# A change to a kernel

A Trainium2 kernel in raw Bass. Each change is traced through the code before it is run; then its result is given, and at the end why.

## The inputs

The reference program's inputs, by name, type and shape:

~~~text
L0_attn_hidden_states: float32 [32, 256, 128]
L0_attn_x_proj_mu: float32 [128]
L0_attn_xl_w1: float32 [32, 128]
L0_attn_xl_w2: float32 [160, 32]
L0_attn_xl_b2: float32 [160]
L0_attn_x_out_w: float32 [128, 160]
L0_attn_x_bias: float32 [5, 128]
L0_attn_r_w: float32 [64, 128]
L0_attn_w_w1: float32 [64, 128]
L0_attn_w_w2: float32 [64, 64]
L0_attn_w_b: float32 [64]
L0_attn_k_w: float32 [64, 128]
L0_attn_v_w: float32 [128, 128]
L0_attn_g_w: float32 [128, 128]
L0_attn_bonus: float32 [4, 16]
L0_attn_gn_weight: float32 [128]
L0_attn_gn_bias: float32 [128]
L0_attn_o_w: float32 [128, 128]
L0_ffn_router_w: float32 [128, 16]
L0_ffn_expert_bias: float32 [16]
L0_ffn_shared_w1: float32 [1, 128, 512]
L0_ffn_shared_b1: float32 [1, 512]
L0_ffn_shared_w2: float32 [1, 512, 128]
L0_ffn_shared_b2: float32 [1, 128]
L0_ffn_routed_w1: float32 [16, 128, 512]
L0_ffn_routed_b1: float32 [16, 512]
L0_ffn_routed_w2: float32 [16, 512, 128]
L0_ffn_routed_b2: float32 [16, 128]
~~~

## The kernel

This version passes the check below. Parts that the changes do not touch are left out, as marked.

~~~python
import numpy as np
import concourse.bass as bass
from concourse import mybir
from contextlib import ExitStack
SEQS, T, C = 32, 256, 128
NH, DK, DV = 4, 16, 32
HK, HV = NH * DK, NH * DV
RANK, NMIX = 32, 5
GATE = 64
N = SEQS * T
EXPERTS, TOPK, HIDDEN = 16, 2, 512
HC = HIDDEN // 128
EPS = 1e-5
UB = 2
UT = UB * T
UNITS = SEQS // UB
TILES = UT // 128
L = 32
NC = T // L
HALVES = [2, 4, 8, 16]
# ... lines 21 to 31 stand in the diff
MIX_R, MIX_W, MIX_K, MIX_V, MIX_G = range(NMIX)
# ... lines 33 to 39 stand in the diff
        "r_w": (C, HK), "k_w": (C, HK), "w_w1": (C, GATE), "w_w2": (UB * GATE, HK), "v_w": (C, HV), "g_w": (C, HV),
        "ident": (128, 128), "near": (128, L), "token_no": (128, TILES * TOPK),
        "o_w": (HV, C), "before": (128, 128), "ones": (128, 128), "router_w": (C, L),
        "expert_no": (128, EXPERTS), "region": (128, EXPERTS),
        "shared_b2": (128, C), "shared_w1": (C, HIDDEN), "shared_w2": (128, HIDDEN)}
# ... lines 45 to 47 left out
    MAT_COLS += _c
FIRST_COLS, EARLY_COLS = MAT_AT["x_out_a"], MAT_AT["o_w"]
def build(nc, hidden, hidden_t, mats_dram, cols_dram, masks_dram, w1_dram, w2_dram, b2_dram, out):
    f32, u32, i32 = mybir.dt.float32, mybir.dt.uint32, mybir.dt.int32
# ... lines 52 to 58 stand in the diff
    with ctx:
        def sb(name, shape, dt=f32):
            return ctx.enter_context(nc.sbuf_tensor(name, shape, dt))
        def pb(name, shape, dt=f32):
            return ctx.enter_context(nc.psum_tensor(name, shape, dt))
        sems = {}
        def sem(name):
            if name not in sems:
                sems[name] = ctx.enter_context(nc.semaphore(name))
            return sems[name]
        mats = sb("mats", [128, MAT_COLS])
        cols = sb("cols", [128, len(COLS)])
# ... lines 71 to 73 left out
        def mat(name):
            r, c = MATS[name]
            return mats[0:r, MAT_AT[name]:MAT_AT[name] + c]
        def col(name, rows=128):
            return cols[0:rows, COL[name]:COL[name] + 1]
# ... lines 79 to 82 left out
        delta = sb("delta", [128, UB, T])
        adapt0 = sb("adapt0", [UB * 2 * RANK, T])
        adapt1a = sb("adapt1a", [128, UT])
        adapt1b = sb("adapt1b", [RANK, UT])
# ... lines 87 to 94 stand in the diff
        K, tot1 = [K_both[:, i, :] for i in range(2)], two("tot1", [128, T])
        R_near, K_near = sb("R_near", [128, NC, NH, L]), sb("K_near", [128, T])
        w1_sb = sb("w1_sb", [128, EXPERTS, HIDDEN + HC])
        w1_flat = w1_sb[:, :, :].rearrange("p e n -> p (e n)")
# ... lines 99 to 112 left out
        o_sq = sb("o_sq", [128, UT // DV, DV + 1])
# ... lines 114 to 120 left out
        rows_both = two("rows", [128, TOPK, TILES, ROW])
        rows = [[rows_both[p][:, k, :, :] for p in range(2)] for k in range(TOPK)]
# ... lines 123 to 130 left out
        chosen = sb("chosen", [128, TILES, TOPK, EXPERTS])
# ... lines 132 to 135 left out
        place_of = sb("place_of", [128, TILES, TOPK, EXPERTS])
        slot_f = sb("slot_f", [128, TILES, TOPK])
        slot = two("slot", [128, TILES, TOPK], u32)
        hide_both = sb("hide", [128, 2, HC, ST])
        hide = [hide_both[:, i, :, :] for i in range(2)]
        hid = hide_both[:, :, :, :].rearrange("p i c t -> p (i c t)").rearrange("p (c t) -> p c t", t=UT)
# ... lines 142 to 148 stand in the diff
        tiles_to = sb("tiles_to", [128, EXPERTS])
# ... lines 150 to 164 stand in the diff
                for i in range(w.shape[1] // UROW)]
        F_RING = 4
        f_z = [hid[:, i, :] for i in range(F_RING)]
        f_out = [norm_work[:, i, :].rearrange("p (n c) -> p n c", c=C) for i in range(F_RING)]
# ... lines 169 to 175 left out
        psB = pb("psB", [128, 4, 512])
        psO = pb("psO", [128, UB, 512])
        O0, O1 = psO[:, 0, :], psO[:, 1, :]
        P0, P1 = psP
# ... lines 180 to 183 left out
        def before(eng, name, u, back=1):
# ... lines 185 to 192 left out
        f_ps = [P0, P1, *(psB[:, i, :] for i in range(4)), O0, O1]
        block = ctx.enter_context(nc.Block())
        @block.sync
        def _(sp):
            sp.dma_start(mats[:, 0:FIRST_COLS], mats_dram[:, 0:FIRST_COLS]).then_inc(sem("first_weights"), 16)
            sp.dma_start(cols[:, :], cols_dram).then_inc(sem("first_weights"), 16)
            sp.dma_start(mats[:, FIRST_COLS:EARLY_COLS], mats_dram[:, FIRST_COLS:EARLY_COLS]).then_inc(sem("weights"), 16)
            def load_h(u):
                for n in range(NMIX):
                    before(sp, f"mixed{n}", u, 2)
                sp.dma_start(hT[u % 2][:, :, 1:T + 1], hidden_t[:, u * UB:(u + 1) * UB, :]).then_inc(sem(f"h_in{u % 2}"), 16)
            def load_res(u):
                before(sp, "z", u)
                sp.dma_start(h_res[:, :, :], hid_v[:, u * TILES:(u + 1) * TILES, :]).then_inc(sem("h_res_in"), 16)
            sp.dma_start(masks[:, :, :], masks_dram).then_inc(sem("masks_in"), 16)
            sp.dma_start(mats[:, EARLY_COLS:MAT_COLS], mats_dram[:, EARLY_COLS:MAT_COLS]).then_inc(sem("late_weights"), 16)
            load_res(0)
            load_h(1)
# ... lines 211 to 217 stand in the diff
                if u + 1 < UNITS:
                    load_h(u + 1)
                sp.dma_start(w2_sb[:, u:u + 1, :, :], w2_dram[:, u:u + 1, :, :]).then_inc(sem("expert_weights"), 16)
                load_res(u - 1)
# ... lines 222 to 225 left out
            sp.dma_start(w2_sb[:, 0:2, :, :], w2_dram[:, 0:2, :, :]).then_inc(sem("expert_weights"), 16)
            def load_w1(e0, e1):
                sp.dma_start(w1_sb[:, e0:e1, :], w1_dram[e0:e1, :, :].rearrange("e p n -> p e n")).then_inc(sem("w1_in"), 16)
            at = lambda n: n // (HIDDEN + HC)
            load_w1(-(-(2 * VD + 4 * UT) // (HIDDEN + HC)), EXPERTS)
            done(sp, "o_ps", UNITS - 2)
            done(sp, "kv_ps", UNITS - 2)
            load_w1(0, at(VD))
            done(sp, "o_ps", UNITS - 1)
            load_w1(at(VD), at(2 * VD))
            done(sp, "attn_ps", UNITS - 1)
            load_w1(at(2 * VD), -(-(2 * VD + 4 * UT) // (HIDDEN + HC)))
            sp.wait_ge(sem("padded"), (EXPERTS + 1) * 16)
# ... lines 239 to 259 stand in the diff
                before(sp, "f_sum_ps", 2 * q + 1, 2 * len(back))
                sp.dma_start(back[q % len(back)], back_v[:, 2 * q * TILES:2 * (q + 1) * TILES, :]).then_inc(sem(f"back_in{q % len(back)}"), 16)
            def f_store(u):
                done(sp, "f_out", u)
                sp.dma_start(out_v[:, u * TILES:(u + 1) * TILES, :], f_out[u % F_RING]).then_inc(sem(f"stored{u % F_RING}"), 16)
            for u in range(UNITS):
                f_store(u)
            for i in range(F_RING):
                sp.wait_ge(sem(f"stored{i}"), UNITS // F_RING * 16)
        @block.tensor
        def _(pe):
            mm = nc.tensor.matmul
            pe.wait_ge(sem("first_weights"), 32)
            def by_seq(ps, w, x):
                pe.nop(nofuse=True)
                for b in range(UB):
                    i = mm(ps[64 * b:64 * b + 64, 0:T], w, x[:, b, :], start=True, stop=True)
                return i
            def mix(ps, n):
                if n < 4:
                    w, a = mat("x_out_a")[32 * n:32 * n + 32, :], adapt1a[32 * n:32 * n + 32, :]
# ... lines 281 to 283 left out
                mm(ps, w, a, start=True, stop=True, **kw).then_inc(sem(f"mix_ps{n}"))
# ... lines 285 to 316 left out
            def a_decay_hid(u):
                done(pe, f"mixed{MIX_W}", u)
                by_seq(P0, mat("w_w1"), mixed[0]).then_inc(sem("decay_hid_ps"))
            def a_r(u):
                done(pe, f"mixed{MIX_R}", u)
                by_seq(P1, mat("r_w"), mixed[1]).then_inc(sem("r_ps"))
# ... lines 323 to 335 left out
            def a_k(u):
                done(pe, f"mixed{MIX_K}", u)
                by_seq(P0, mat("k_w"), mixed[0]).then_inc(sem("k_ps"))
# ... lines 339 to 349 left out
            def a_g(u):
                done(pe, f"mixed{MIX_G}", u)
                mm(P1, mat("g_w"), flat(mixed[0]), start=True, stop=True).then_inc(sem("g_ps"))
# ... lines 353 to 386 left out
                    last = nc.tensor.transpose(psB[:, 0, c2 * 128:(c2 + 1) * 128], K[u % 2][:, c2 * 128:(c2 + 1) * 128], mat("ident"))
# ... lines 388 to 429 left out
            def c_turn(u):
                done(pe, "x1", u)
                for j in range(TILES):
                    last = nc.tensor.transpose(O0[:, j * 128:(j + 1) * 128], rows[0][u % 2][:, j, 0:C], mat("ident"))
                last.then_inc(sem("x1T_ps"))
            def c_logits(u):
# ... lines 436 to 438 left out
                for q in range(4):
                    last = mm(O0[32 * q:32 * q + 32, 0:TILES * L].rearrange("p (n t) -> p n t", t=L), mat("router_w"), x[:, q, :, :],
                              start=True, stop=True, tile_position=(0, 32 * q))
                last.then_inc(sem("logits_ps"))
            def c_place(u):
                done(pe, "seen", u)
                ps = O0[:, 64:64 + TILES * EXPERTS].rearrange("p (n e) -> p n e", e=EXPERTS)
                mm(ps, mat("before"), either[:, :, 1:TILES + 1].rearrange("p e n -> p n e"), start=True, stop=False)
                mm(ps, mat("ones"), seen[:, :, 0:TILES].rearrange("p e n -> p n e"), start=False, stop=True).then_inc(sem("place_ps"))
                if u == UNITS - 1:
                    done(pe, "place", u)
                    pe.nop(nofuse=True)
                    mm(O0[:, 0:EXPERTS], mat("ones"), seen[:, :, TILES], start=True, stop=True).then_inc(sem("counts_ps"))
# ... lines 452 to 458 stand in the diff
                    table_turn()
                if c == 0:
                    done(pe, "x1T", u)
# ... lines 462 to 465 left out
                mm(O1, mat("shared_w1")[:, c * 128:(c + 1) * 128], x1T[u % 2][:, :], start=True, stop=True).then_inc(sem(f"hid_ps{c}"))
            def f_down(u, half):
                if half == 0:
                    done(pe, "hid3", u)
                for j in range(2 * half, 2 * half + 2):
                    for c in range(HC):
                        last = mm(O1[:, j * 128:(j + 1) * 128], hid[:, c, j * 128:(j + 1) * 128],
                                  mat("shared_w2")[:, c * 128:(c + 1) * 128], start=(c == 0), stop=(c == HC - 1))
# ... lines 474 to 505 left out
                at(4, a_w)
            pipeline(body)
            def keep_on(ps, n):
# ... lines 509 to 537 stand in the diff
            pe.wait_ge(sem("expert_weights"), (UNITS - 1) * 16)
# ... lines 539 to 556 stand in the diff
                if u % 2 == 0:
                    pe.wait_ge(sem(f"back_in{q % len(back)}"), (q // len(back) + 1) * 16)
                before(pe, "f_z", u, len(f_ps))
                pe.nop(nofuse=True)
                to, b = f_ps[u % len(f_ps)].rearrange("p (n c) -> p n c", c=C), back[q % len(back)][:, u % 2 * TILES:(u % 2 + 1) * TILES, :]
                mm(to, mat("ident"), b[:, :, 0:C], start=True, stop=False)
                mm(to, mat("ident"), b[:, :, C:2 * C], start=False, stop=True).then_inc(sem("f_sum_ps"))
            keep_on(P0, 10)
# ... lines 565 to 567 left out
        def _(act):
            A = nc.scalar.activation
# ... lines 570 to 572 left out
            def a_adapt0(u):
# ... lines 574 to 576 left out
                A(adapt0[:, :], P1[:, 0:T], ACT.Tanh).then_inc(sem("adapt0"))
            def a_adapt1a(u):
# ... lines 579 to 581 left out
                A(unflat(adapt1a[:, :]), psP_both[:, :, 0:T], ACT.Tanh, bias=col("xl_b2a")).then_inc(sem("adapt1a"))
            def a_adapt1b(u):
# ... lines 584 to 586 left out
                A(unflat(adapt1b[:, :]), psP_both[0:RANK, :, T:2 * T], ACT.Tanh, bias=col("xl_b2b", RANK)).then_inc(sem("adapt1b"))
            def a_decay_hid(u):
# ... lines 589 to 591 left out
                A(decay_hid[:, :], P0[:, 0:T], ACT.Tanh).then_inc(sem("decay_hid"))
# ... lines 593 to 600 left out
            def a_r_near(u):
# ... lines 602 to 607 left out
                A(near[:, :, 0], raw[:, :, 0], ACT.Copy, scale=col("bonus")).then_inc(sem("r_near"))
            def a_w(u):
# ... lines 610 to 612 left out
                A(exp_w[:, :], P0[:, 0:T], ACT.Exp, bias=col("w_b")).then_inc(sem("exp_w"))
            def a_decay(u):
# ... lines 615 to 617 left out
                A(tot1[u % 2][:, :], exp_w[:, :], ACT.Exp, scale=-1.0).then_inc(sem("decay"))
            def a_k(u):
# ... lines 620 to 622 left out
                A(K[u % 2][:, :], P0[:, 0:T], ACT.Copy).then_inc(sem("k_done"))
            def a_k_near(u):
# ... lines 625 to 629 left out
                A(near[:, :, 1], raw[:, :, 1], ACT.Copy, scale=col("bonus")).then_inc(sem("k_near"))
# ... lines 631 to 639 left out
            def a_g(u):
# ... lines 641 to 643 left out
                A(gate[u % 2][:, :], P1, ACT.Tanh, scale=0.5).then_inc(sem("gate_tanh"))
# ... lines 645 to 653 left out
            def b_chunk_decay(u):
# ... lines 655 to 657 left out
                A(chunk_decay[:, :, 1:NC], tot["32"][:, 1:NC].unsqueeze(1).broadcast_to([128, DV, NC - 1]), ACT.Copy).then_inc(sem("chunk_decay"))
            def b_o(u):
# ... lines 660 to 662 left out
                A(o_sb[u % 2][:, :].rearrange("p (b n) -> p b n", b=UB), psB[:, 2:4, 0:T], ACT.Copy).then_inc(sem("o_sb"))
            def c_sq(u):
# ... lines 665 to 667 left out
                A(o_sq[:, :, 0:DV], o_sb[u % 2][:, :].rearrange("p (n v) -> p n v", v=DV), ACT.Square, scale=DV ** -0.5).then_inc(sem("o_sq"))
            def c_aff(u):
# ... lines 670 to 672 left out
                A(O0, o_turned, ACT.Identity, bias=col("gn_b"), scale=col("gn_w")).then_inc(sem("o_aff"))
            def scattered(u, back):
                if u >= back:
                    act.wait_ge(sem(f"scattered{u % 2}"), ((u - back) // 2 + 1) * TILES * TOPK * 16)
# ... lines 677 to 684 left out
            def c_rows1(u):
                done(act, "x1", u)
                A(rows[1][u % 2][:, :, 0:C], rows[0][u % 2][:, :, 0:C], ACT.Copy).then_inc(sem("rows1"))
            def c_x1T(u):
# ... lines 689 to 691 left out
                A(x1T[u % 2][:, :], O0, ACT.Copy).then_inc(sem("x1T"))
            def c_logits(u):
# ... lines 694 to 696 left out
                A(logits_T[:, :], O0[:, 0:TILES * L], ACT.Identity, bias=col("router_b")).then_inc(sem("logits_T"))
            def c_top_exp(u):
                done(act, "top_gap", u)
                A(top_exp[:, :], top_gap[:, :], ACT.Exp).then_inc(sem("top_exp"))
            def f_hid(u, c):
# ... lines 702 to 704 left out
                A(hid[:, c, :], O1, ACT.Relu, bias=col(f"shared_b1_{c}")).then_inc(sem(f"hid{c}"))
            def body(at):
# ... lines 707 to 727 left out
                at(2, a_k_near)
                at(2, a_decay)
                at(-1, c_top_exp)
# ... lines 731 to 742 stand in the diff
                act.wait_ge(sem("e_y"), j + 1)
# ... lines 744 to 757 stand in the diff
                done(act, "f_shift", u)
                if u >= F_RING:
                    act.wait_ge(sem(f"stored{i}"), u // F_RING * 16)
                act.nop(nofuse=True)
                for j in range(TILES):
                    last = A(f_out[i][:, j, :], f_z[i][:, j * C:(j + 1) * C], ACT.Identity,
                             bias=f_shift[i][:, j:j + 1], scale=f_rstd[i][:, j:j + 1])
# ... lines 765 to 768 left out
        def _(pool):
            G = nc.gpsimd
            G.memset(chunk_decay[:, :, 0], 0.0)
            G.memset(minus_half[:, :], -0.5)
            G.memset(o_sq[:, :, DV], EPS)
            for p in range(2):
                last = G.memset(hT[p][:, :, 0:1], 0.0)
            last.then_inc(sem("hT_edge"))
            G.memset(either[:, :, 0], 0.0)
            G.memset(running[:, :, 0], 0.0)
            G.memset(running[:, :, 1:TILES + 1], 1.0)
            G.memset(k_tok[:, :, :, :], 0.0)
            G.memset(ones_row[:, :], 1.0)
            for p in range(2):
                G.memset(rows_both[p][:, :, :, :], 0.0)
            G.memset(pad_rows[:, :, :], 0.0)
            G.memset(v_flat[0], 0.0)
# ... lines 786 to 792 stand in the diff
            def b_step(u, i):
                m, m2, w = lv[i], lv[i + 1], 2 ** i
                pairs = (tot1[u % 2] if i == 0 else tot[m])[:, :].rearrange("p (n two) -> p n two", two=2)
# ... lines 796 to 805 left out
                G.tensor_tensor(tot[m2][:, :], pairs[:, :, 0], pairs[:, :, 1], ALU.mult)
                k_left = K[u % 2][:, :].rearrange("p (n two w) -> p n two w", two=2, w=w)[:, :, 0, :]
                G.tensor_tensor(k_left, k_left, pairs[:, :, 1].unsqueeze(2).broadcast_to([128, T // (2 * w), w]), ALU.mult)
# ... lines 809 to 820 left out
            def c_o_rstd(u):
# ... lines 822 to 824 left out
                G.tensor_tensor(o_rstd[:, :], o_var[:, :], minus_half[:, :], ALU.pow).then_inc(sem("o_rstd"))
            def c_rstd(u):
# ... lines 827 to 829 left out
                G.tensor_tensor(z_rstd[:, :], z_std[:, :], minus_half[:, 0:TILES], ALU.pow).then_inc(sem("z_rstd"))
# ... lines 831 to 850 left out
            def e_scatter(j, i):
                pool.wait_ge(sem("e_yw"), j + 1)
                pool.nop(nofuse=True)
                for s in range(SUB):
                    G.indirect_dma_start(back_dram[:, :], bass.IndirectOffsetOnAxis(row_in[i][:, s, AT_DEST:AT_DEST + 1].bitcast(u32), 0),
                                         yw[i][:, s, :], None, bounds_check=TRASH - 1, oob_is_err=False).then_inc(sem(f"e_back{i // 2}"), 16)
# ... lines 857 to 861 left out
            def f_scales(u):
# ... lines 863 to 866 left out
                G.tensor_scalar(f_var[i][:, :], f_moments[i][:, :, 1], EPS, None, ALU.add).then_inc(sem("var_eps"))
                done(pool, "var_eps", u)
                G.tensor_tensor(f_rstd[i][:, :], f_var[i][:, :], minus_half[:, 0:TILES], ALU.pow).then_inc(sem("f_rstd"))
# ... lines 870 to 872 left out
        def _(dve):
            V = nc.vector
            dve.wait_ge(sem("first_weights"), 32)
            V.tensor_scalar(xl_prev[:, :], mat("xl_w1"), col("x_mu"), None, ALU.mult).then_inc(sem("xl_parts"))
            dve.wait_ge(sem("xl_parts"), 1)
            V.tensor_tensor(xl_cur[:, :], mat("xl_w1"), xl_prev[:, :], ALU.subtract).then_inc(sem("xl_parts"))
            dve.wait_ge(sem("weights"), 16)
            v_wt = mat("v_w").rearrange("p (h v) -> p h v", v=DV)
            V.tensor_reduce(v_mean[:, :], v_wt, AX.X, ALU.add).then_inc(sem("v_mean"))
            dve.wait_ge(sem("v_mean"), 1)
            V.tensor_scalar(v_mean[:, :], v_mean[:, :], 1.0 / DV, None, ALU.mult).then_inc(sem("v_mean"))
            dve.wait_ge(sem("v_mean"), 2)
            V.tensor_tensor(v_wc[:, :, :], v_wt, v_mean[:, :].unsqueeze(2).broadcast_to([C, NH, DV]), ALU.subtract).then_inc(sem("v_wc"))
# ... lines 886 to 894 left out
            def a_mul(u, n):
# ... lines 896 to 899 left out
                V.scalar_tensor_tensor(ps, ps, col(f"x_bias{n}"), delta[:, :, :], ALU.add, ALU.mult).then_inc(sem(f"mul{n}"))
            def a_add(u, n):
# ... lines 902 to 909 left out
                V.tensor_tensor(mixed[MIX_BUF[n]][:, :, :], unflat(psP[MIX_BANK[n]]), hT[u % 2][:, :, 1:T + 1], ALU.add).then_inc(sem(f"mixed{n}"))
            def a_gate(u):
                done(dve, "gate_tanh", u)
                V.scalar_tensor_tensor(gate[u % 2][:, :], gate[u % 2][:, :], 1.0, P1, ALU.add, ALU.mult).then_inc(sem("gate"))
            def b_pair(u, j):
                done(dve, f"level_ps{j}", u)
                to = pair[:, :, :, :, :].rearrange("p b c h t -> p b (c h t)")
                if j == 0:
# ... lines 918 to 920 left out
                    V.tensor_tensor(to.rearrange("p b (x t) -> p b x t", t=L), psB[:, 0:2, 0:2 * NH * L].rearrange("p b (x t) -> p b x t", t=L),
                                    m, ALU.mult).then_inc(sem("pair0"))
# ... lines 923 to 933 left out
            def b_state(u):
# ... lines 935 to 938 left out
                V.tensor_tensor_scan(state[:, :, :].rearrange("p v c -> p (v c)"), chunk_decay[:, :, :].rearrange("p v c -> p (v c)"),
                                     psB[:, 1, 0:DV * NC], 0.0, ALU.mult, ALU.add).then_inc(sem("state"))
            heads = lambda t: t.rearrange("p (n v) -> p n v", v=DV)
            def c_var(u):
# ... lines 943 to 945 left out
                V.tensor_reduce(o_var[:, :], o_sq[:, :, :], AX.X, ALU.add).then_inc(sem("o_var"))
            def c_norm(u):
# ... lines 948 to 950 left out
                V.tensor_tensor(heads(o_norm), heads(o_sb[u % 2][:, :]), o_rstd[:, :].unsqueeze(2).broadcast_to([128, UT // DV, DV]),
                                ALU.mult).then_inc(sem("o_norm"))
# ... lines 953 to 957 left out
            def c_gated(u):
# ... lines 959 to 961 left out
                V.scalar_tensor_tensor(o_gated[:, :], O0, 0.5, gate[u % 2][:, :], ALU.mult, ALU.mult).then_inc(sem("o_gated"))
            def c_z(u):
# ... lines 964 to 967 left out
                V.tensor_tensor(flat(z[:, :, :]), O0, flat(h_res[:, :, :]), ALU.add).then_inc(sem("z"))
            def c_bn(u):
# ... lines 970 to 980 left out
                V.tensor_scalar(z_std[:, :], moments[:, :, 1], EPS, None, ALU.add).then_inc(sem("z_var"))
            def c_shift(u):
                done(dve, "z_rstd", u)
                V.scalar_tensor_tensor(z_shift[:, :], moments[:, :, 0], -1.0, z_rstd[:, :], ALU.mult, ALU.mult).then_inc(sem("z_shift"))
            def scattered(u, back):
                if u >= back:
                    dve.wait_ge(sem(f"scattered{u % 2}"), ((u - back) // 2 + 1) * TILES * TOPK * 16)
# ... lines 988 to 1008 left out
            def c_chosen(u):
# ... lines 1010 to 1012 left out
                V.tensor_tensor(chosen[:, :, :, :], top_idx[:, :, 0:TOPK].unsqueeze(3).broadcast_to([128, TILES, TOPK, EXPERTS]),
                                mat("expert_no").unsqueeze(1).unsqueeze(1).broadcast_to([128, TILES, TOPK, EXPERTS]),
                                ALU.is_equal).then_inc(sem("top_steps"))
                topped(u, "chosen")
                V.tensor_tensor(either[:, :, 1:TILES + 1].rearrange("p e n -> p n e"), chosen[:, :, 0, :], chosen[:, :, 1, :], ALU.add).then_inc(sem("top_steps"))
            def c_seen(u):
                topped(u, "either")
                V.tensor_tensor_scan(seen[:, :, :].rearrange("p e n -> p (e n)"), running[:, :, :].rearrange("p e n -> p (e n)"),
                                     either[:, :, :].rearrange("p e n -> p (e n)"), 0.0, ALU.mult, ALU.add).then_inc(sem("seen"))
            def c_place(u):
                done(dve, "place_ps", u)
                V.tensor_tensor(place[:, :, :], O0[:, 64:64 + TILES * EXPERTS].rearrange("p (n e) -> p n e", e=EXPERTS),
                                mat("region").unsqueeze(1).broadcast_to([128, TILES, EXPERTS]), ALU.add).then_inc(sem("place"))
                V.tensor_copy(either[:, :, 0], seen[:, :, TILES])
            def make_table():
                step = [0]
                def link(ins):
                    step[0] += 1
                    ins.then_inc(sem("table_step"))
                    dve.wait_ge(sem("table_step"), step[0])
# ... lines 1033 to 1055 stand in the diff
                                ALU.mult).then_inc(sem("slot_steps"))
                done(dve, "top_exp", u)
                V.tensor_scalar(top_sum[:, :], top_exp[:, :], 1.0, None, ALU.add).then_inc(sem("slot_steps"))
                slotted(u, "place_of")
                V.tensor_reduce(slot_f[:, :, :], place_of[:, :, :, :], AX.X, ALU.add).then_inc(sem("slot_steps"))
# ... lines 1061 to 1063 left out
                if u >= 2:
                    V.tensor_scalar(dests[u % 2], dests[u % 2], float(2 * TOPK * UT), None, ALU.add)
# ... lines 1066 to 1068 left out
                V.tensor_tensor(rows[1][u % 2][:, :, AT_W], rows[0][u % 2][:, :, AT_W], top_exp[:, :], ALU.mult).then_inc(sem("slots"))
                if u == UNITS - 1:
                    make_table()
            def f_base(u):
# ... lines 1073 to 1075 left out
                V.tensor_tensor(base_out[:, u * TILES:(u + 1) * TILES, :], O1.rearrange("p (n c) -> p n c", c=C),
                                rows[0][u % 2][:, :, 0:C], ALU.add).then_inc(sem("base_out"))
# ... lines 1078 to 1109 left out
                at(2, a_add, MIX_R)
            pipeline(body)
            dve.wait_ge(sem("tile_table"), 1)
            dve.wait_ge(sem("b2_ready"), 1)
# ... lines 1114 to 1149 stand in the diff
                before(dve, "f_out", u, F_RING)
                dve.nop(nofuse=True)
                V.tensor_tensor(f_z[i], f_ps[u % len(f_ps)], base_out[:, u * TILES:(u + 1) * TILES, :].rearrange("p n c -> p (n c)"),
                                ALU.add).then_inc(sem("f_z"))
# ... lines 1154 to 1165 left out
            def f_scale(u):
# ... lines 1167 to 1170 left out
                V.scalar_tensor_tensor(f_shift[i][:, :], f_moments[i][:, :, 0], -1.0, f_rstd[i][:, :], ALU.mult, ALU.mult).then_inc(sem("f_shift"))
# ... lines 1172 to 1177 left out
def pack(i):
    m = np.zeros((128, MAT_COLS), np.float32)
    def put(name, a):
        r, c = MATS[name]
        m[:r, MAT_AT[name]:MAT_AT[name] + c] = a
    g = lambda n: np.asarray(i["L0_attn_" + n])
    f = lambda n: np.asarray(i["L0_ffn_" + n])
    put("xl_w1", np.tile(g("xl_w1").T, (1, 2)))
    put("xl_w2", np.tile(g("xl_w2").T, (UB * 2, 1)))
    put("x_out_a", g("x_out_w").T[:128])
    put("x_out_b", g("x_out_w").T[128:])
    for n in ("r_w", "k_w", "w_w1", "v_w", "g_w", "o_w"):
        put(n, g(n).T)
    put("w_w2", np.tile(g("w_w2").T, (UB, 1)))
    p = np.arange(128)
    put("ident", np.eye(128, dtype=np.float32))
    s, t = p[:, None] % L, np.arange(L)[None, :]
    put("near", ((s == t) | ((s % 2 == 0) & (t == s + 1))).astype(np.float32))
    put("before", (p[:, None] < p[None, :]).astype(np.float32))
# ... lines 1197 to 1203 stand in the diff
    put("shared_w1", f("shared_w1")[0])
    put("shared_w2", f("shared_w2")[0].reshape(HC, 128, C).transpose(1, 0, 2).reshape(128, HIDDEN))
    c = np.zeros((128, len(COLS)), np.float32)
    def putc(name, a):
        c[:len(a), COL[name]] = a
    putc("x_mu", g("x_proj_mu"))
    putc("xl_b2a", g("xl_b2")[:128])
    putc("xl_b2b", g("xl_b2")[128:])
    for n in range(NMIX):
        putc(f"x_bias{n}", g("x_bias")[n])
    putc("router_b", np.tile(np.pad(f("expert_bias"), (0, L - EXPERTS)), 4))
    putc("w_b", np.tile(g("w_b"), UB))
# ... lines 1216 to 1223 stand in the diff
        putc(f"shared_b1_{h}", f("shared_b1")[0][h * 128:(h + 1) * 128])
    right = np.arange(L // 2)[None, :]
    masks = np.stack([((s // w) % 2 == 0) & (s // (2 * w) == right // w) for w in HALVES], 1)
    masks = np.tile(masks, (1, 1, 2 * NH)).astype(np.uint32)
    b1 = f("routed_b1").reshape(EXPERTS, HC, 128).transpose(0, 2, 1)
    w1 = np.ascontiguousarray(np.concatenate([f("routed_w1"), b1], axis=2))
    w2 = np.ascontiguousarray(f("routed_w2").reshape(EXPERTS, HC, 128, C).transpose(2, 0, 1, 3))
    b2 = np.ascontiguousarray(np.broadcast_to(f("routed_b2"), (128, EXPERTS, C)))
    return {"in_mats": m, "in_cols": c, "in_masks": masks, "in_w1": w1, "in_w2": w2, "in_b2": b2}
def kernel(**inputs):
# ... lines 1234 to 1236 left out
    h = np.ascontiguousarray(inputs["L0_attn_hidden_states"])
    arrays = {"in_hidden": h, "in_hidden_t": np.ascontiguousarray(h.transpose(2, 0, 1)), **pack(inputs)}
    aps = [nc.dram_tensor(n, a.shape, mybir.dt.from_np(a.dtype), kind="ExternalInput").ap() for n, a in arrays.items()]
    out = nc.dram_tensor("out", (SEQS, T, C), mybir.dt.float32, kind="ExternalOutput").ap()
# ... lines 1241 to 1243 left out
~~~

## The check

Each version is built for the chip and then run in the instruction-level simulator with its race detector on. The run must end, and the outputs must be finite and agree with the reference within bounds. A version can fail by a data race, a semaphore race, a deadlock, NaN or inf, wrong values, a read of memory that it has not written, or a refusal by the build. The simulator fills memory that was never written with NaN and refuses most reads of bytes that still belong to an earlier tile.

## Change 1, to the kernel above

~~~diff
--- before.py
+++ after.py
@@ -21,11 +21,12 @@
 GROUPS = UB * NH // 2
 ST = 256
 SUB = ST // 128
-RING = 8
-W_RING = 4
-ETILES = (N * TOPK + EXPERTS * (ST - 1)) // ST
-TABLE = -(-ETILES // RING) * RING
-CAP = N + ST
+RING = 6
+W_RING = 3
+PART = 128
+ETILES = -(-((N * TOPK + EXPERTS * (PART - 1)) // PART) // SUB)
+TABLE = -(-ETILES // RING) * RING * SUB
+CAP = N + PART
 ROW = C + 4
 AT_W, AT_DEST = C, C + 1
 TRASH = N * TOPK
@@ -33,7 +34,7 @@
 MIX_ORDER = [MIX_W, MIX_R, MIX_K, MIX_V, MIX_G]
 MIX_BANK = {MIX_W: 0, MIX_R: 1, MIX_K: 0, MIX_V: 1, MIX_G: 1}
 MIX_BUF = {n: i % 2 for i, n in enumerate(MIX_ORDER)}
-COLS = (["x_mu", "router_b", "xl_b2a", "xl_b2b"] + [f"x_bias{n}" for n in range(NMIX)] + ["w_b", "bonus", "gn_w", "gn_b", "tile_no", "tile_row", "head0", "head1", "head2", "head3"]
+COLS = (["x_mu", "router_b", "xl_b2a", "xl_b2b"] + [f"x_bias{n}" for n in range(NMIX)] + ["w_b", "bonus", "gn_w", "gn_b", "tile_no0", "tile_no1", "tile_row0", "tile_row1", "head0", "head1", "head2", "head3"]
         + [f"shared_b1_{c}" for c in range(HC)])
 COL = {n: i for i, n in enumerate(COLS)}
 MATS = {"xl_w1": (C, 2 * RANK), "xl_w2": (UB * 2 * RANK, RANK * NMIX), "x_out_a": (128, C), "x_out_b": (RANK, C),
@@ -52,7 +53,7 @@
     ALU, ACT, AX = mybir.AluOpType, mybir.ActivationFunctionType, mybir.AxisListType
     hid_v = hidden.rearrange("b t c -> (b t) c").rearrange("(n p) c -> p n c", p=128)
     out_v = out.rearrange("b t c -> (b t) c").rearrange("(n p) c -> p n c", p=128)
-    rows_dram = nc.dram_tensor("dispatched_rows", (EXPERTS * CAP + ST, ROW), f32).ap()
+    rows_dram = nc.dram_tensor("dispatched_rows", (EXPERTS * CAP + PART, ROW), f32).ap()
     back_dram = nc.dram_tensor("expert_results", (N * TOPK, C), f32).ap()
     back_v = back_dram.rearrange("(n p k) c -> p n (k c)", p=128, k=TOPK)
     ctx = ExitStack()
@@ -87,8 +88,7 @@
         mixed = two("mixed", [128, UB, T])
         decay_hid = sb("decay_hid", [UB * GATE, T])
         exp_w = sb("exp_w", [128, T])
-        w1_ring = sb("w1_ring", [128, W_RING, HIDDEN + HC])
-        w1b = [w1_ring[:, i, :] for i in range(W_RING)]
+        w1_ring = sb("w1_ring", [128, 4, HIDDEN + HC])
         ring_flat = w1_ring[:, :, :].rearrange("p r n -> p (r n)")
         R = [ring_flat[:, i * NH * T:(i + 1) * NH * T].rearrange("p (c h t) -> p c h t", h=NH, t=L) for i in range(2)]
         K_both = sb("K", [128, 2, T])
@@ -142,7 +142,7 @@
         base_out = sb("base_out", [128, UNITS * TILES, C])
         w2_sb = sb("w2_sb", [128, EXPERTS, HC, C])
         b2_sb = sb("b2_sb", [128, EXPERTS, C])
-        pad_rows = sb("pad_rows", [128, SUB, ROW])
+        pad_rows = sb("pad_rows", [128, 1, ROW])
         counts = sb("counts", [128, EXPERTS])
         ci = sb("ci", [128, 2, EXPERTS], i32)
         tiles_f = sb("tiles_f", [128, EXPERTS])
@@ -150,15 +150,18 @@
         ones_row = sb("ones_row", [128, EXPERTS])
         first_row = sb("first_row", [128, EXPERTS + 1])
         row_step = sb("row_step", [128, EXPERTS])
-        past, past_row = sb("past", [128, EXPERTS]), sb("past_row", [128, EXPERTS])
-        tab = sb("tab", [128, 2])
+        past, past_row = sb("past", [128, 2, EXPERTS]), sb("past_row", [128, 2, EXPERTS])
+        tab = sb("tab", [128, 2, 2])
         yw_all = sb("yw_all", [128, RING, SUB, C])
         tile_ei = sb("tile_ei", [1, TABLE], i32)
-        tile_ri = place_of[0:1, :, :, :].rearrange("p n k e -> p (n k e)")[:, 0:TABLE].bitcast(i32)
+        tile_ri = sb("tile_ri", [1, TABLE], i32)
         row_in = [r[:, i * SUB:(i + 1) * SUB, :] for r in (rows[0][0], rows[1][0], rows[1][1], rows[0][1]) for i in range(2)]
         xTe = [x1T[0][:, i * ST:(i + 1) * ST] for i in range(2)]
         ye = [K[i].rearrange("p (s c) -> p s c", c=C) for i in range(2)]
         yw = [yw_all[:, i, :, :] for i in range(RING)]
+        w1b = [[w1_ring[:, 2 * i + s, :] for s in range(SUB)] for i in range(2)]
+        w1b.append([t[:, 0:HIDDEN + HC] for t in (o_sq[:, :, :].rearrange("p n v -> p (n v)"), R_near[:, :, :, :].rearrange("p c h t -> p (c h t)"))])
+        b2b = [mixed[i // 2][:, i % 2, :].rearrange("p (s c) -> p s c", c=C) for i in range(W_RING)]
         UROW = 2 * TILES * TOPK * C
         back = [w[:, i * UROW:(i + 1) * UROW].rearrange("p (n c) -> p n c", c=TOPK * C)
                 for w in (w2_sb[:, :, :, :].rearrange("p e c n -> p (e c n)"), *v_flat)
@@ -211,7 +214,7 @@
             sp.dma_start(b2_sb[:, :, :], b2_dram).then_inc(sem("late_weights"), 16)
             sp.wait_ge(sem("pad_rows"), 1)
             def write_pad(e):
-                sp.dma_start(rows_dram[e * CAP:e * CAP + ST, :].rearrange("(s p) c -> p s c", p=128), pad_rows[:, :, :]).then_inc(sem("padded"), 16)
+                sp.dma_start(rows_dram[e * CAP:e * CAP + PART, :], pad_rows[:, 0, :]).then_inc(sem("padded"), 16)
             write_pad(EXPERTS)
             load_h(2)
             for u in range(2, UNITS):
@@ -239,21 +242,22 @@
             for p in range(2):
                 sp.wait_ge(sem(f"scattered{p}"), UNITS // 2 * TILES * TOPK * 16)
             sp.wait_ge(sem("tile_table"), 1)
-            def load_rows(j, i):
+            def load_rows(j, i, turn):
                 if not (isinstance(j, int) and j < RING):
-                    sp.wait_ge(sem(f"e_back{i // 2}"), (j - i) * (2 * SUB * 16 // RING))
+                    sp.wait_ge(sem(f"e_back{i // 2}"), turn * (2 * SUB * 16))
                 for t in range(2):
-                    sp.nop(nofuse=True)
-                    r = sp.value_load(tile_ri[0:1, bass.ds(j + t, 1)], min_val=0, max_val=EXPERTS * CAP)
-                    sp.dma_start(row_in[i + t], rows_dram[bass.ds(r, ST), :].rearrange("(s p) c -> p s c", p=128)).then_inc(sem(f"e_rows_in{i // 2}"), 16)
+                    for s in range(SUB):
+                        sp.nop(nofuse=True)
+                        r = sp.value_load(tile_ri[0:1, bass.ds(j * SUB + t * SUB + s, 1)], min_val=0, max_val=EXPERTS * CAP)
+                        sp.dma_start(row_in[i + t][:, s, :], rows_dram[bass.ds(r, PART), :]).then_inc(sem(f"e_rows_in{i // 2}"), 16)
             done(sp, "base_out", UNITS - 2)
             for j in range(0, RING, 2):
                 if j == RING - 2:
                     done(sp, "base_out", UNITS - 1)
-                load_rows(j, j)
-            with sp.Fori(0, TABLE // RING - 1) as ring:
+                load_rows(j, j, 0)
+            with sp.Fori(0, ETILES // RING - 1) as ring:
                 for i in range(0, RING, 2):
-                    load_rows(sp.snap(ring * RING + (i + RING)), i)
+                    load_rows(sp.snap(ring * RING + (i + RING)), i, sp.snap(ring + 1))
             for q in range(RING // 2):
                 sp.wait_ge(sem(f"e_back{q}"), sum(i % RING // 2 == q for i in range(ETILES)) * SUB * 16)
             for q in range(UNITS // 2):
@@ -452,7 +456,9 @@
             def table_turn():
                 pe.wait_ge(sem("tab"), 1)
                 for i in range(2):
-                    last = nc.tensor.transpose(P0[0:1, i * 128:(i + 1) * 128], tab[:, i:i + 1], mat("ident"))
+                    for q in range(2):
+                        at = (2 * i + q) * 128
+                        last = nc.tensor.transpose(P0[0:1, at:at + 128], tab[:, i, q:q + 1], mat("ident"))
                 last.then_inc(sem("tab_ps"))
             def f_up(u, c):
                 if u == UNITS - 1 and c == 3:
@@ -509,29 +515,32 @@
                 for _ in range(n):
                     mm(ps, mat("ident"), mats[:, 0:512], start=True, stop=True)
             up_ps = lambda p: psB[:, 2 * p:2 * p + 2, :]
-            def e_turn(j, i):
-                pe.wait_ge(sem(f"e_rows_in{i // 2}"), (j - i) * (32 // RING) + 32)
+            def e_turn(i, turn):
+                pe.wait_ge(sem(f"e_rows_in{i // 2}"), turn * (2 * SUB * 16) + 2 * SUB * 16)
                 for s in range(SUB):
                     last = nc.tensor.transpose(psP[i % 2][:, s * 128:(s + 1) * 128], row_in[i][:, s, 0:C], mat("ident"))
                 last.then_inc(sem("e_turn_ps"))
-            def e_up(j, i):
+            def e_up(j, i, w):
                 p = i % 2
                 pe.wait_ge(sem("e_xT"), j + 1)
                 pe.wait_ge(sem("e_w1"), j + 1)
                 pe.nop(nofuse=True)
                 for c in range(HC):
-                    last = mm(up_ps(p)[:, c // 2, (c % 2) * ST:(c % 2 + 1) * ST], w1b[i % W_RING][:, c * 128:(c + 1) * 128], xTe[p],
-                              start=True, stop=True)
+                    for s in range(SUB):
+                        at = (c % 2) * ST + s * PART
+                        last = mm(up_ps(p)[:, c // 2, at:at + PART], w1b[w][s][:, c * 128:(c + 1) * 128], xTe[p][:, s * PART:(s + 1) * PART],
+                                  start=True, stop=True)
                 last.then_inc(sem("e_up_ps"))
             def e_down(j, i):
                 p = i % 2
-                e = pe.value_load(tile_ei[0:1, bass.ds(j, 1)], min_val=0, max_val=EXPERTS - 1)
+                es = [pe.value_load(tile_ei[0:1, bass.ds(j * SUB + s, 1)], min_val=0, max_val=EXPERTS - 1) for s in range(SUB)]
                 pe.wait_ge(sem("e_hid"), j + 1)
+                pe.wait_ge(sem("e_hid3"), j + 1)
                 pe.nop(nofuse=True)
                 for s in range(SUB):
                     for c in range(HC):
                         last = mm(psO[:, p, s * 128:(s + 1) * 128], hide[p][:, c, s * 128:(s + 1) * 128],
-                                  w2_sb[:, bass.ds(e, 1), c, :].rearrange("p e c -> p (e c)"), start=(c == 0), stop=(c == HC - 1))
+                                  w2_sb[:, bass.ds(es[s], 1), c, :].rearrange("p e c -> p (e c)"), start=(c == 0), stop=(c == HC - 1))
                 last.then_inc(sem("e_down_ps"))
             keep_on(P1, 4)
             done(pe, "base_out", UNITS - 1)
@@ -539,18 +548,18 @@
             pe.wait_ge(sem("b2_ready"), 1)
             pe.wait_ge(sem("tile_table"), 1)
             e_turn(0, 0)
-            e_turn(1, 1)
-            e_up(0, 0)
+            e_turn(1, 0)
+            e_up(0, 0, 0)
             with pe.Fori(0, (ETILES - 1) // RING) as ring:
                 for i in range(RING):
-                    e_turn(pe.snap(ring * RING + (i + 2)), (i + 2) % RING)
-                    e_up(pe.snap(ring * RING + (i + 1)), (i + 1) % RING)
-                    e_down(pe.snap(ring * RING + i), i)
+                    e_turn((i + 2) % RING, pe.snap(ring + (i + 2) // RING))
+                    e_up(pe.snap(ring * RING + (i + 1)), (i + 1) % RING, (i + 1) % W_RING)
+                    e_down(pe.snap(ring * RING + i), i % RING)
             for j in range((ETILES - 1) // RING * RING, ETILES):
                 if j + 2 < ETILES:
-                    e_turn(j + 2, (j + 2) % RING)
+                    e_turn((j + 2) % RING, (j + 2) // RING)
                 if j + 1 < ETILES:
-                    e_up(j + 1, (j + 1) % RING)
+                    e_up(j + 1, (j + 1) % RING, (j + 1) % W_RING)
                 e_down(j, j % RING)
             def f_sum(u):
                 q = u // 2
@@ -731,12 +740,14 @@
                 at(0, c_aff)
                 at(-1, f_hid, 2)
             pipeline(body)
-            def e_hid(j, i):
+            def e_hid(j, i, w):
                 p = i % 2
                 act.wait_ge(sem("e_up_ps"), j + 1)
-                for c in range(HC):
-                    last = A(hide[p][:, c, :], psB[:, 2 * p + c // 2, (c % 2) * ST:(c % 2 + 1) * ST], ACT.Relu,
-                             bias=w1b[i % W_RING][:, HIDDEN + c:HIDDEN + c + 1])
+                for c in range(HC - 1):
+                    for s in range(SUB):
+                        at = (c % 2) * ST + s * PART
+                        last = A(hide[p][:, c, s * PART:(s + 1) * PART], psB[:, 2 * p + c // 2, at:at + PART], ACT.Relu,
+                                 bias=w1b[w][s][:, HIDDEN + c:HIDDEN + c + 1])
                 last.then_inc(sem("e_hid"))
             def e_weigh(j, i):
                 p = i % 2
@@ -744,14 +755,14 @@
                 for s in range(SUB):
                     last = A(yw[i][:, s, :], ye[p][:, s, :], ACT.Copy, scale=row_in[i][:, s, AT_W:AT_W + 1])
                 last.then_inc(sem("e_yw"))
-            e_hid(0, 0)
+            e_hid(0, 0, 0)
             with act.Fori(0, (ETILES - 1) // RING) as ring:
                 for i in range(RING):
-                    e_hid(act.snap(ring * RING + (i + 1)), (i + 1) % RING)
-                    e_weigh(act.snap(ring * RING + i), i)
+                    e_hid(act.snap(ring * RING + (i + 1)), (i + 1) % RING, (i + 1) % W_RING)
+                    e_weigh(act.snap(ring * RING + i), i % RING)
             for j in range((ETILES - 1) // RING * RING, ETILES):
                 if j + 1 < ETILES:
-                    e_hid(j + 1, (j + 1) % RING)
+                    e_hid(j + 1, (j + 1) % RING, (j + 1) % W_RING)
                 e_weigh(j, j % RING)
             def f_norm(u):
                 i = u % F_RING
@@ -786,7 +797,7 @@
             G.memset(v_flat[1], 0.0).then_inc(sem("zeroed"))
             pool.wait_ge(sem("weights"), 16)
             pool.wait_ge(sem("zeroed"), 1)
-            G.iota(pad_rows[:, :, AT_DEST:AT_DEST + 1].bitcast(i32), pattern=[[0, SUB], [1, 1]], base=TRASH, channel_multiplier=1).then_inc(sem("pad_rows"))
+            G.iota(pad_rows[:, :, AT_DEST:AT_DEST + 1].bitcast(i32), pattern=[[0, 1], [1, 1]], base=TRASH, channel_multiplier=1).then_inc(sem("pad_rows"))
             pool.wait_ge(sem("late_weights"), 32)
             G.tensor_tensor(b2_sb[:, :, :], b2_sb[:, :, :], mat("shared_b2").unsqueeze(1).broadcast_to([128, EXPERTS, C]),
                             ALU.add).then_inc(sem("b2_ready"))
@@ -1033,23 +1044,26 @@
                 dve.wait_ge(sem("counts_ps"), 1)
                 V.memset(first_row[:, EXPERTS:EXPERTS + 1], float(EXPERTS * CAP))
                 link(V.tensor_copy(counts[:, :], O0[:, 0:EXPERTS]))
-                link(V.tensor_scalar(ci[:, 0, :], counts[:, :], float(ST - 1), None, ALU.add))
-                link(V.tensor_scalar(ci[:, 1, :], ci[:, 0, :], ST.bit_length() - 1, None, ALU.logical_shift_right))
+                link(V.tensor_scalar(ci[:, 0, :], counts[:, :], float(PART - 1), None, ALU.add))
+                link(V.tensor_scalar(ci[:, 1, :], ci[:, 0, :], PART.bit_length() - 1, None, ALU.logical_shift_right))
                 link(V.tensor_copy(tiles_f[:, :], ci[:, 1, :]))
                 link(V.tensor_tensor_scan(tiles_to[:, :], ones_row[:, :], tiles_f[:, :], 0.0, ALU.mult, ALU.add))
-                V.tensor_scalar(past[:, :], tiles_to[:, :], col("tile_no"), None, ALU.is_le)
+                for q in range(2):
+                    V.tensor_scalar(past[:, q, :], tiles_to[:, :], col(f"tile_no{q}"), None, ALU.is_le)
                 link(V.tensor_tensor(first_row[:, 0:EXPERTS], counts[:, :], mat("region"), ALU.add))
-                link(V.scalar_tensor_tensor(first_row[:, 0:EXPERTS], tiles_to[:, :], float(-ST), first_row[:, 0:EXPERTS], ALU.mult, ALU.add))
+                link(V.scalar_tensor_tensor(first_row[:, 0:EXPERTS], tiles_to[:, :], float(-PART), first_row[:, 0:EXPERTS], ALU.mult, ALU.add))
                 link(V.tensor_tensor(row_step[:, :], first_row[:, 1:EXPERTS + 1], first_row[:, 0:EXPERTS], ALU.subtract))
-                link(V.tensor_tensor(past_row[:, :], past[:, :], row_step[:, :], ALU.mult))
-                V.tensor_reduce(tab[:, 0:1], past[:, :], AX.X, ALU.add)
-                link(V.tensor_reduce(tab[:, 1:2], past_row[:, :], AX.X, ALU.add))
-                link(V.scalar_tensor_tensor(tab[:, 1:2], tab[:, 1:2], col("tile_row"), first_row[:, 0:1], ALU.add, ALU.add))
-                V.tensor_scalar(tab[:, 0:1], tab[:, 0:1], float(EXPERTS - 1), None, ALU.min)
-                V.tensor_scalar(tab[:, 1:2], tab[:, 1:2], float(EXPERTS * CAP), None, ALU.min).then_inc(sem("tab"))
+                link(V.tensor_tensor(past_row[:, :, :], past[:, :, :], row_step[:, :].unsqueeze(1).broadcast_to([128, 2, EXPERTS]), ALU.mult))
+                V.tensor_reduce(tab[:, 0, :], past[:, :, :], AX.X, ALU.add)
+                link(V.tensor_reduce(tab[:, 1, :], past_row[:, :, :], AX.X, ALU.add))
+                for q in range(2):
+                    last = V.scalar_tensor_tensor(tab[:, 1, q:q + 1], tab[:, 1, q:q + 1], col(f"tile_row{q}"), first_row[:, 0:1], ALU.add, ALU.add)
+                link(last)
+                V.tensor_scalar(tab[:, 0, :], tab[:, 0, :], float(EXPERTS - 1), None, ALU.min)
+                V.tensor_scalar(tab[:, 1, :], tab[:, 1, :], float(EXPERTS * CAP), None, ALU.min).then_inc(sem("tab"))
                 dve.wait_ge(sem("tab_ps"), 1)
                 V.tensor_copy(tile_ei[:, :], P0[0:1, 0:TABLE])
-                V.tensor_copy(tile_ri[:, :], P0[0:1, 128:128 + TABLE]).then_inc(sem("tile_table"))
+                V.tensor_copy(tile_ri[:, :], P0[0:1, 256:256 + TABLE]).then_inc(sem("tile_table"))
             def c_slots(u):
                 done(dve, "place", u)
                 V.tensor_tensor(place_of[:, :, :, :], chosen[:, :, :, :], place[:, :, :].unsqueeze(2).broadcast_to([128, TILES, TOPK, EXPERTS]),
@@ -1114,36 +1128,51 @@
             def e_xT(j, p):
                 dve.wait_ge(sem("e_turn_ps"), j + 1)
                 V.tensor_copy(xTe[p], psP[p][:, 0:ST]).then_inc(sem("e_xT"))
-            def e_w1(j, i):
-                e = dve.value_load(tile_ei[0:1, bass.ds(j, 1)], min_val=0, max_val=EXPERTS - 1)
+            def e_w1(j, w):
+                es = [dve.value_load(tile_ei[0:1, bass.ds(j * SUB + s, 1)], min_val=0, max_val=EXPERTS - 1) for s in range(SUB)]
                 if not (isinstance(j, int) and j < W_RING):
                     dve.wait_ge(sem("e_hid"), j + (1 - W_RING))
-                dve.nop(nofuse=True)
-                V.tensor_copy(w1b[i % W_RING][:, :], w1_sb[:, bass.ds(e, 1), :].rearrange("p e n -> p (e n)")).then_inc(sem("e_w1"))
-            def e_y(j, p):
-                e = dve.value_load(tile_ei[0:1, bass.ds(j, 1)], min_val=0, max_val=EXPERTS - 1)
+                    dve.wait_ge(sem("e_hid3"), j + (1 - W_RING))
+                    dve.wait_ge(sem("e_y"), j + (1 - W_RING))
+                dve.nop(nofuse=True)
+                for s in range(SUB):
+                    V.tensor_copy(b2b[w][:, s:s + 1, :], b2_sb[:, bass.ds(es[s], 1), :])
+                    last = V.tensor_copy(w1b[w][s], w1_sb[:, bass.ds(es[s], 1), :].rearrange("p e n -> p (e n)"))
+                last.then_inc(sem("e_w1"))
+            def e_hid3(j, p, w):
+                c = HC - 1
+                dve.wait_ge(sem("e_up_ps"), j + 1)
+                for s in range(SUB):
+                    at = (c % 2) * ST + s * PART
+                    last = V.tensor_scalar(hide[p][:, c, s * PART:(s + 1) * PART], psB[:, 2 * p + c // 2, at:at + PART],
+                                           w1b[w][s][:, HIDDEN + c:HIDDEN + c + 1], 0.0, ALU.add, ALU.max)
+                last.then_inc(sem("e_hid3"))
+            def e_y(j, p, w):
                 dve.wait_ge(sem("e_down_ps"), j + 1)
-                dve.nop(nofuse=True)
-                V.tensor_tensor(ye[p], psO[:, p, 0:ST].rearrange("p (s c) -> p s c", c=C),
-                                b2_sb[:, bass.ds(e, 1), :].broadcast_to([128, SUB, C]), ALU.add).then_inc(sem("e_y"))
+                dve.wait_ge(sem("e_w1"), j + 1)
+                dve.nop(nofuse=True)
+                V.tensor_tensor(ye[p], psO[:, p, 0:ST].rearrange("p (s c) -> p s c", c=C), b2b[w], ALU.add).then_inc(sem("e_y"))
             dve.wait_ge(sem("w1_in"), 4 * 16)
-            for j in range(3):
+            for j in range(2):
                 e_w1(j, j)
-                if j < 2:
-                    e_xT(j, j)
-            with dve.Fori(0, (ETILES - 1) // W_RING) as quad:
-                for i in range(W_RING):
-                    dve.wait_ge(sem("e_up_ps"), quad * W_RING + (i + 1))
-                    e_xT(dve.snap(quad * W_RING + (i + 2)), i % 2)
-                    e_w1(dve.snap(quad * W_RING + (i + 3)), (i + 3) % W_RING)
-                    e_y(dve.snap(quad * W_RING + i), i % 2)
-            for j in range((ETILES - 1) // W_RING * W_RING, ETILES):
+                e_xT(j, j)
+            e_hid3(0, 0, 0)
+            e_xT(2, 0)
+            e_w1(2, 2)
+            e_hid3(1, 1, 1)
+            with dve.Fori(0, (ETILES - 3) // RING) as ring:
+                for i in range(RING):
+                    e_y(dve.snap(ring * RING + i), i % 2, i % W_RING)
+                    e_xT(dve.snap(ring * RING + (i + 3)), (i + 3) % 2)
+                    e_w1(dve.snap(ring * RING + (i + 3)), i % W_RING)
+                    e_hid3(dve.snap(ring * RING + (i + 2)), i % 2, (i + 2) % W_RING)
+            for j in range((ETILES - 3) // RING * RING, ETILES):
+                e_y(j, j % 2, j % W_RING)
+                if j + 3 < ETILES:
+                    e_xT(j + 3, (j + 3) % 2)
+                    e_w1(j + 3, j % W_RING)
                 if j + 2 < ETILES:
-                    dve.wait_ge(sem("e_up_ps"), j + 1)
-                    e_xT(j + 2, j % 2)
-                if j + 3 < ETILES:
-                    e_w1(j + 3, (j + 3) % W_RING)
-                e_y(j, j % 2)
+                    e_hid3(j + 2, j % 2, (j + 2) % W_RING)
             def f_add(u):
                 i = u % F_RING
                 done(dve, "f_sum_ps", u)
@@ -1197,7 +1226,7 @@
     put("ones", np.ones((128, 128), np.float32))
     put("router_w", np.pad(f("router_w"), ((0, 0), (0, L - EXPERTS))))
     put("expert_no", np.broadcast_to(np.arange(EXPERTS, dtype=np.float32), (128, EXPERTS)))
-    put("region", np.broadcast_to(np.arange(EXPERTS, dtype=np.float32) * CAP + ST, (128, EXPERTS)))
+    put("region", np.broadcast_to(np.arange(EXPERTS, dtype=np.float32) * CAP + PART, (128, EXPERTS)))
     n = (np.arange(TILES)[None, :, None] * 128 + p[:, None, None]) * TOPK + np.arange(TOPK)
     put("token_no", n.reshape(128, -1).astype(np.float32))
     put("shared_b2", np.broadcast_to(f("shared_b2")[0], (128, C)))
@@ -1216,8 +1245,9 @@
     putc("bonus", np.tile(g("bonus").reshape(-1), UB))
     putc("gn_w", g("gn_weight"))
     putc("gn_b", g("gn_bias"))
-    putc("tile_no", p.astype(np.float32))
-    putc("tile_row", p.astype(np.float32) * ST)
+    for q in range(2):
+        putc(f"tile_no{q}", (p + 128 * q).astype(np.float32))
+        putc(f"tile_row{q}", (p + 128 * q).astype(np.float32) * PART)
     for n in range(NH):
         putc(f"head{n}", ((p // DK) % NH == n).astype(np.float32))
     for h in range(HC):
~~~

### Trace

1. The hunks in order.
 - Constants: `RING=6`, `W_RING=3`, `PART=128`; new `ETILES`, `TABLE`, `CAP`.
 - `COLS`: two `tile_no` and two `tile_row` columns.
 - `rows_dram` has PART spare rows. `w1_ring` keeps 4 slots. `pad_rows` shrinks. `past`, `past_row` and `tab` double. `tile_ri` gets its own tensor. `w1b` is 3 pairs, two in `w1_ring`, one in `o_sq` and `R_near`. `b2b` lies in `mixed`.
 - SP: `write_pad`; `load_rows` does one DMA per 128 rows.
 - PE: `table_turn` does four transposes; `e_turn`, `e_up` and `e_down` work per half, with a new wait on `e_hid3`.
 - ACT: `e_hid` does c=0..2.
 - Pool: iota shape. DVE: table maths, `e_w1`, new `e_hid3`, `e_y` with `b2b`, new loop order.
 - Pack: `region` and columns.

2. Constants. N*TOPK is 16384, and 16*127=2032 makes 18416; //128 gives 143, halved and rounded up gives ETILES=72. TABLE is 12*6*2=144. At most 143 parts exist, so 144 entries suffice. 72 divides by 6 and 6 by both 2 and 3, so slot parities survive each loop turn.

3. Table. `P0[0:1, at:at + 128]` takes at=0,128,256,384, exactly 512 fp32, one bank. Experts are read at 0:144 and rows at 256:400, matching `at = (2 * i + q) * 128`. A part's row is region+count-128*tiles_to+128*t, so the last part ends at region+count and the first starts no lower than region-127, inside the 128 pad rows at e*CAP. Parts past the end are clamped to EXPERTS*CAP, where `write_pad(EXPERTS)` wrote 128 rows and `rows_dram` ends. All values stay far below 2^24. `link(last)` covers the q=0 write because VectorE is strict FIFO.

4. Pads. The iota over `[[0, 1], [1, 1]]` gives TRASH+p, beyond `bounds_check=TRASH - 1`, so pad rows are skipped. The memset left their weights zero.

5. Row loads. Each pair issues 4 DMAs, 64 per turn on `e_rows_in`; `e_turn` waits for 64, 128, ... up to 768, always the full total. Reload turn waits for `e_back` at turn*64, that is both earlier tiles times two scatters times 16. Fori runs 11 trips, turns 1..11, j to 70, index to 143. The last SP wait is 24*2*16=768. Pool's loop over `e_scatter` is left out; the printed `e_scatter` raises 32 per tile, which matches. `row_in` 4 and 5 are now `rows[1][1]`, guarded by the `scattered1` wait.

6. New homes. `o_sq` holds 16*33=528 floats and `R_near` 8*4*32=1024; both cover 516. `b2b` is [128,2,128] out of 256-float halves of `mixed`. Could the last unit still read these? DVE enters after its own `f_base` and after `w1_in` reaches 64, whose last load follows `attn_ps` of the last unit; PE's matmuls complete in order. `R` needs 2048 of 2064 floats in `w1_ring`, as before.

7. DVE priming: w1(0), xT(0), w1(1), xT(1), hid3(0), xT(2), w1(2), hid3(1). PE does turn 0, turn 1, up(0), then turn 2, up(1), down(0). hid3(0) needs up(0), which has its operands; xT(2) needs turn 2, which follows up(0); hid3(1) needs up(1), whose xT and w1 are done. Nothing circles.

8. Middle trip i: `e_y(i)`, xT(i+3), w1(i+3), hid3(i+2). xT(i+3) needs turn(i+3), issued by PE right after down(i). hid3(i+2) needs up(i+2), whose xT(i+2) and w1(i+2) came one trip earlier. down(i+1) needs hid3(i+1), also one trip earlier. At i=3, turn(6) needs scatters 0 and 1, which depend only on `e_y` 0 and 1. Progress holds. The tail starts at 66: (72-3)//6=11 trips, with guards at j+3 and j+2; hid3 reaches 71 and so does w1.

9. Reuse. w1(j) waits `e_hid`, `e_hid3` and `e_y` at j-2, so tile j-3 has left `w1b` and `b2b`; `e_hid` there implies that up(j-3) completed. xT(i+3) overwrites the operand of up(i+1), which hid3(i+1) already awaited through `e_up_ps`. up(j) overwrites psB after down(j-2) awaited both `e_hid` and `e_hid3`. hide chunk 3 is rewritten after `e_y(i)` awaited down(i). psO: down(j) follows hid3(j), issued after `e_y(j-2)`; ACT's `e_hid(j)` also follows a weigh that awaited `e_y` at j-1. That holds in the tail, where no w1 runs.

10. `e_y` reads `b2b` copies that carry no increment of their own. The w1 copy after them raises `e_w1`, awaited at j+1, and the queue is FIFO. The addition has one PSUM input, and all SBUF operands start at partition 0. `tensor_scalar` with a [128,1] SBUF pointer and immediate 0.0 under add, max is bias and Relu, the same as ACT.

11. Bank sharing. c=2 on ACT and c=3 on DVE both have c//2=1, bank 2p+1, and both start on `e_up_ps`. Nothing orders these two reads. The Trainium skill's PSUM page says ScalarE-read against VectorE-read on one bank and quadrant raises a collision on silicon. Is it a race for the check? Columns are disjoint (0:256 and 256:512) and neither access writes, so no byte conflicts; a check that treats two reads in one bank as a conflict would refuse it. That stays the open risk.

12. Space. `yw_all` drops 2048 bytes and `pad_rows` 528; `tile_ri` adds 576, `tile_ei` 256, the small tables about 150. The net is lower. Registers per loop rise (12 value loads on DVE, PE and SP, from 8); the printed lines give no limit.

13. The end. f_sum overwrites psB after down(71) awaited both hid semaphores, and O0 and O1 after `back_in`, which follows every `e_back`.

14. Weighing: the order, the counts and the values all close. The riskiest new access is `e_hid3` reading bank 2p+1 beside ACT; as a read against a read on other columns it should not count as a data race, and PE's next write is closed by `pe.wait_ge(sem("e_hid3"), j + 1)`. A pass is expected, with a bank conflict as the chief alternative.

Verdict before the run: it passes the check (chance of passing: 72 in 100).

### Result

The version failed with a data race.

~~~text
PsumBankConflict: PSUM bank conflict (core 0): Activation READ(psB) and the earlier DVE READ(psB) both use PSUM bank 3, partitions 0-31, and nothing orders them: the earlier instruction is DVE instruction #933 and engine Activation is only synchronized with DVE instructions through #926.
Prior Instruction I-12228 : DVE TensorScalarPtr out=[dt.float32@hide_set+896:[[2048, 128], [1, 128]]] in=[dt.float32@psB_set+896:[[2048, 128], [1, 128]], dt.float32@w1_ring_set+1031:[[2064, 128], [1, 1]], 0] op0=AluOpType.add reverse0=False op1=AluOpType.max reverse1=False apply_transpose=False is_tensor_scalar_addr=False is_scalar_tensor_tensor=False is_tensor_tensor_scan=False negate_second_output=False  update:S[e_hid3]++1
Current Instruction I-7939 : ACT Activation out=[dt.float32@hide_set+512:[[2048, 128], [1, 128]]] in=[dt.float32@psB_set+512:[[2048, 128], [1, 128]], dt.float32@w1_ring_set+514:[[2064, 128], [1, 1]], 1, 0] func=ActivationFunctionType.Relu 
~~~

## Trying a fix

Step 11 left this open. Bank 3 holds both reads: ACT at `psB_set+512` is c=2, s=0; DVE at +896, instruction #933, is c=3, s=1; ACT knows DVE only through #926. The repair orders that pair alone, keeping chunks 0 and 1 free to overlap.

~~~diff
--- before.py
+++ after.py
@@ -744,9 +744,11 @@
                 p = i % 2
                 act.wait_ge(sem("e_up_ps"), j + 1)
-                for c in range(HC - 1):
+                for c in [HC - 2, *range(HC - 2)]:
                     for s in range(SUB):
                         at = (c % 2) * ST + s * PART
                         last = A(hide[p][:, c, s * PART:(s + 1) * PART], psB[:, 2 * p + c // 2, at:at + PART], ACT.Relu,
                                  bias=w1b[w][s][:, HIDDEN + c:HIDDEN + c + 1])
+                    if c == HC - 2:
+                        last.then_inc(sem("e_hid2"))
                 last.then_inc(sem("e_hid"))
             def e_weigh(j, i):
@@ -1143,4 +1145,5 @@
                 c = HC - 1
                 dve.wait_ge(sem("e_up_ps"), j + 1)
+                dve.wait_ge(sem("e_hid2"), j + 1)
                 for s in range(SUB):
                     at = (c % 2) * ST + s * PART
~~~

ACT now reads chunk 2 first and raises `e_hid2` once per tile; DVE reads chunk 3 only after that count. Chunks 0 and 1 lie in bank 2p. No wait circles: `e_hid(j+2)` needs at most `e_y(j)`, which DVE issues before `e_hid3(j+2)`. Bank reuse stays behind `e_down`. One more semaphore is used, and a later fault may have been hidden, so a pass is likely but not certain. Chance of passing: 83 in 100.

The patched version passed the check.

The added wait orders the pair: DVE's chunk 3 now starts after ACT's last read of chunk 2, which cures the fault in the simulator; the patched version was not run on a chip. It gives up the overlap of those two chunks and holds what DVE issues after that wait behind ACT's chunk 2; the split of work stays. The forecast's "Chunks 0 and 1 lie in bank 2p" mixes two counts: that is row 2p of `psB`, whose row 1 the message calls bank 3.

## Why change 1 failed

The rule comes from the message: two engines' accesses to one PSUM bank and the same partitions need an order, even when both are reads. Before the change ACT alone read all four chunks. A chip would be harmed where the reads overlap: the Trainium skill's PSUM page measured ScalarE-read with VectorE-read on one bank and quadrant as an error, with mostly wrong data, disjoint columns included.

The trace in hindsight. Step 11 found the cause and went wrong in how it weighed it. It found the pair and the missing order: "Nothing orders these two reads." It even recalled that the Trainium skill's PSUM page reports this read pair as a collision. It then argued that "neither access writes, so no byte conflicts" and left the pair as an open risk.

That judged the conflict by bytes. The same page says to guard by bank and quadrant, not by address. The printed index `2 * p + c // 2` and the two lone `e_up_ps` waits were enough to forecast the failure.

Step 14 repeated the error with "as a read against a read on other columns it should not count". The line it offered, `pe.wait_ge(sem("e_hid3"), j + 1)`, orders PE's later work and says nothing between ACT's and DVE's reads of the same tile.

Step 5's "now `rows[1][1]`" is loose: entries 4 and 5 were already that buffer. Step 9's "in the tail, where no w1 runs" is too broad: under the guard `if j + 3 < ETILES` the tail turns 66 to 68 still run `e_w1` for tiles 69 to 71, though the order it claims for psO holds there as well. The counts in steps 2, 5, 8 and 12 hold.

To carry over. When a change moves part of one engine's PSUM evacuation to another engine, compute the bank of every chunk and see that semaphores, directly or through other engines' waits, order any two engines' accesses to the same bank and quadrant, reads on separate columns included.
